# A change to a kernel

A Trainium2 kernel in raw Bass. Each change is traced through the code before it is run; then its result is given, and at the end why.

## The inputs

From the reference program:

~~~python
kernel_name = 'mk_adaln_attn_ffn_d2_seqx_r8_a56a9b'
~~~

The reference program's inputs, by name, type and shape:

~~~text
x: float32 [4, 256, 128]
cond_512: float32 [4, 64]
itok_BxS_0_999: int32 [4, 256]
itok_BxS_0_4: int32 [4, 256]
cond_64: float32 [4, 64]
fside_Bx32_0: float32 [4, 32]
mask_BxS_ik0: int32 [4, 256]
L0_cond_W_dec: float32 [64, 3870]
L0_cond_b_dec: float32 [3870]
L0_cond_V: float32 [30, 128]
L0_attn_Wq: float32 [128, 128]
L0_attn_bq: float32 [128]
L0_attn_Wk: float32 [128, 128]
L0_attn_bk: float32 [128]
L0_attn_Wv: float32 [128, 128]
L0_attn_bv: float32 [128]
L0_attn_Wproj: float32 [16, 128]
L0_attn_log_bandwidth: float32 [16]
L0_cond2_pw_g: float32 [125, 128]
L0_cond2_pw_b: float32 [125, 128]
L0_cond2_cp_g: float32 [5, 128]
L0_cond2_cp_b: float32 [5, 128]
L0_cond2_tm_g: float32 [5, 128]
L0_cond2_tm_b: float32 [5, 128]
L0_cond2_ms_g: float32 [3, 128]
L0_cond2_ms_b: float32 [3, 128]
L0_cond2_mem_W1: float32 [64, 128]
L0_cond2_mem_b1: float32 [128]
L0_cond2_mem_W2: float32 [128, 128]
L0_cond2_mem_b2: float32 [128]
L0_cond2_mem_g: float32 [128]
L0_cond2_mem_be: float32 [128]
L0_cond2_noi_W1: float32 [64, 128]
L0_cond2_noi_b1: float32 [128]
L0_cond2_noi_W2: float32 [128, 128]
L0_cond2_noi_b2: float32 [128]
L0_cond2_noi_g: float32 [128]
L0_cond2_noi_be: float32 [128]
L0_cond2_res_W1: float32 [32, 128]
L0_cond2_res_b1: float32 [128]
L0_cond2_res_W2: float32 [128, 128]
L0_cond2_res_b2: float32 [128]
L0_cond2_res_g: float32 [128]
L0_cond2_res_be: float32 [128]
L0_cond2_int_W1: float32 [768, 128]
L0_cond2_int_b1: float32 [128]
L0_cond2_int_W2: float32 [128, 128]
L0_cond2_int_b2: float32 [128]
L0_cond2_int_g: float32 [128]
L0_cond2_int_be: float32 [128]
L0_cond2_aw: float32 [6]
L0_ffn_W_in: float32 [128, 512]
L0_ffn_b_in: float32 [512]
L0_ffn_W_out: float32 [512, 128]
L0_ffn_b_out: float32 [128]
L1_cond_weight: float32 [128, 128]
L1_cond_bias: float32 [128]
L1_cond_affine_w: float32 [128, 64]
L1_cond_affine_b: float32 [128]
L1_attn_Wq: float32 [128, 128]
L1_attn_bq: float32 [128]
L1_attn_Wk: float32 [128, 128]
L1_attn_bk: float32 [128]
L1_attn_Wv: float32 [128, 128]
L1_attn_bv: float32 [128]
L1_attn_Wp: float32 [128, 128]
L1_attn_bp: float32 [128]
L1_attn_lambda_q1: float32 [8, 1, 8]
L1_attn_lambda_k1: float32 [8, 1, 8]
L1_attn_lambda_q2: float32 [8, 1, 8]
L1_attn_lambda_k2: float32 [8, 1, 8]
L1_cond2_k_aff_w: float32 [128, 64]
L1_cond2_k_aff_b: float32 [128]
L1_cond2_k_w: float32 [128, 128]
L1_cond2_k_b: float32 [128]
L1_cond2_o_aff_w: float32 [128, 64]
L1_cond2_o_aff_b: float32 [128]
L1_cond2_o_w: float32 [128, 128]
L1_cond2_o_b: float32 [128]
L1_ffn_wqkv: float32 [2, 128, 1536]
L1_ffn_q_scale: float32 [2, 64]
L1_ffn_k_scale: float32 [2, 64]
L1_ffn_wo: float32 [2, 512, 128]
L1_ffn_ln_g: float32 [2, 128]
L1_ffn_ln_b: float32 [2, 128]
L1_ffn_w1: float32 [2, 128, 682]
L1_ffn_b1: float32 [2, 682]
L1_ffn_w2: float32 [2, 341, 128]
L1_ffn_b2: float32 [2, 128]
~~~

## The kernel

This version passes the check below. Parts that the changes do not touch are left out, as marked.

~~~python
from contextlib import ExitStack
import numpy as np
import concourse.bass as bass
from concourse import mybir
F32 = mybir.dt.float32
BF16 = mybir.dt.bfloat16
I32 = mybir.dt.int32
ALU = mybir.AluOpType
ACT = mybir.ActivationFunctionType
AX = mybir.AxisListType
P = 128
B, S = 4, 256
TOK = B * S
NT = TOK // P
H = 16
HD = P // H
KDEC = 30
BANK = 512
DEPTH = 2
LH, LD = 8, 64
WIN = 64
FF = 512
HID = P * 4 * 2 // 3
GT = (HID + P - 1) // P
# ... lines 25 to 28 left out
PACKS = [
# ... lines 30 to 35 left out
    + [("st_b1", 3), ("st_b2", 3), ("st_g", 3), ("st_be", 3)]
    + [("pw", 2 * P), ("cp", 2 * P), ("tm", 2 * P), ("ms", 2 * P), ("iota", 1)]
# ... lines 38 to 44 stand in the diff
     ] * DEPTH + [[("cosq", S), ("sinq", S), ("cosk", S), ("sink", S), ("pair", 2)]]
ROPE = len(PACKS) - 1
LAYER0 = ROPE - DEPTH
def pack_columns():
    at, widths = {}, []
# ... lines 50 to 53 left out
            c += width
        widths.append(c)
# ... lines 56 to 62 stand in the diff
            "prepared_pe": ("st_hidden", "st_out", "st_mean", "st_var", "int_bias_product", "win_q_product",
                            "style_product", "demod_product"),
            "prepared_act": ("bw_exp", "bw_ln", "w6_exp", "st_exp", "st_ln", "st_rstd", "lam_exp"),
# ... lines 66 to 71 stand in the diff
        def sem(name):
            name = place[name][0] if name in place else name
            if name not in sems:
                sems[name] = ctx.enter_context(nc.semaphore(name))
            return sems[name]
        def prepared(step):
            return sem(step), place[step][1]
        def sb(name, shape, dt=F32):
            return ctx.enter_context(nc.sbuf_tensor(name, shape, dt))
        arena = sb("arena", [P, ARENA])
        def at(first, count, rows=P):
            return arena[0:rows, first:first + count]
        wt = [at(12 * TOK, WIDTHS[0])] + [sb(f"pack{n}_sb", [P, WIDTHS[n]]) for n in range(1, len(PACKS))]
        def w(name, layer=None, rows=P):
            if layer is not None:
                n = LAYER0 + layer
            else:
                n = next(n for n in range(len(PACKS)) if (n, name) in COLS)
            c, width = COLS[n, name]
            return wt[n][0:rows, c:c + width]
        ps = ctx.enter_context(nc.psum_tensor("ps", [P, 8 * BANK], F32))
        def banks(first, count=2):
            return ps[:, first * BANK:(first + count) * BANK]
        halves = [slice(0, BANK), slice(BANK, TOK)]
        tile = [slice(t * P, (t + 1) * P) for t in range(NT)]
        bat = [slice(b * S, (b + 1) * S) for b in range(B)]
        x1T = sb("x1T", [P, TOK])
        x2T = sb("x2T", [P, TOK])
        x3T = sb("x3T", [P, TOK])
        fT = x1T
        idt = w("ident")
        meanm = w("mean")
# ... lines 104 to 110 stand in the diff
            return sm[0:rows, used[0] - n:used[0]]
        def rep(ap, shape):
            return ap.to_broadcast(shape)
        mm = nc.tensor.matmul
        links = [0]
        def chained(dve):
            def link(ins):
                links[0] += 1
                ins.then_inc(sem("dve_chain"), 1)
                dve.wait_ge(sem("dve_chain"), links[0])
# ... lines 121 to 133 left out
            pe.wait_ge(sem("u_ready"), 2)
# ... lines 135 to 149 left out
                              ALU.add).then_inc(sem("u_ready"), 1)
        def act_decode(act):
            act.wait_ge(sem("u_ready"), 2)
# ... lines 153 to 161 left out
        sel_bf = sb("sel_bf", [96, H], BF16)
        qT, kT = at(2 * TOK, TOK), at(3 * TOK, TOK)
        v_tok = at(4 * TOK, TOK)
        z_all, z_rest = at(5 * TOK, TOK, 96), at(6 * TOK, TOK, 96)
# ... lines 166 to 169 left out
        z_parts = sb("z_parts", [96, TOK], BF16)
# ... lines 171 to 174 left out
        BY_ACT = 6
# ... lines 176 to 179 left out
        def pe_bump(pe, before):
            for n in range(2):
                pe.wait_ge(sem("h_ready"), n + 1)
                if n == 0:
                    pe.wait_ge(sem("u_ready"), 2)
# ... lines 185 to 187 left out
                mm(banks(2)[:, halves[n]], w("wk"), hT[:, halves[n]], start=True, stop=True).then_inc(sem("k_product"), 1)
# ... lines 189 to 201 left out
            for t in range(NT):
                nc.tensor.transpose(banks(2, 1)[:, t * H:(t + 1) * H], zk_raw[:, tile[t]],
                                    idt[0:H, 0:H]).then_inc(sem("zk_product"), 1)
# ... lines 205 to 211 stand in the diff
                if h >= 2:
                    pe.wait_ge(sem("bump_act"), BY_ACT * (h - 1))
                    pe.wait_ge(sem("bump_dve"), (8 - BY_ACT) * (h - 1))
                one_head = rep(sel_bf[:, h:h + 1], [96, P])
# ... lines 216 to 219 left out
            def average(h):
                pe.wait_ge(sem("bump_ready"), h + 1)
                if h == 0:
                    pe.wait_ge(sem("demod_ln"), 3)
                    pe.wait_ge(*prepared("int_bias"))
# ... lines 225 to 245 left out
        def act_bump_main(act, before):
# ... lines 247 to 252 left out
            for h in range(H):
# ... lines 254 to 258 left out
                for b, jt in CHUNKS[:BY_ACT]:
                    act.activation(bump[h % 2][:, (2 * b + jt) * S:(2 * b + jt + 1) * S],
                                   zq_of(h, b), ACT.Abs,
                                   bias=zk_neg[:, (2 * b + jt) * H + h:(2 * b + jt) * H + h + 1]
                                   ).then_inc(sem("bump_act"), 1)
        def dve_bump(dve):
# ... lines 265 to 274 left out
            dve.wait_ge(*prepared("bw_ln"))
            link(dve.tensor_tensor(bw_tmp[2], bw_tmp[2], bw_tmp[0], ALU.add))
            link(dve.reciprocal(inv_bw, bw_tmp[2]))
        def dve_bump_main(dve, before):
# ... lines 279 to 284 left out
            dve.tensor_tensor(v_tok.rearrange("p (t c) -> p t c", t=NT),
                              banks(6).rearrange("p (t c) -> p t c", t=NT),
                              rep(w("bv").unsqueeze(1), [P, NT, P]), ALU.add).then_inc(sem("v_ready"), 1)
            for x in range(2):
                dve.wait_ge(sem("z_product"), x + 1)
                dve.tensor_copy(z_pair[:, x * P:(x + 1) * P], banks(x, 1)[:, 0:P]).then_inc(sem("z_pair_ready"), 1)
# ... lines 291 to 305 stand in the diff
                              rep(inv_bw[:, 1:1 + H].unsqueeze(1), [P, NT, H]), ALU.mult).then_inc(sem("zk_ready"), 1)
# ... lines 307 to 309 left out
            for h in range(H):
# ... lines 311 to 315 left out
                for b, jt in CHUNKS[BY_ACT:]:
                    dve.tensor_scalar(bump[h % 2][:, (2 * b + jt) * S:(2 * b + jt + 1) * S],
                                      zq_of(h, b),
                                      zk[:, (2 * b + jt) * H + h:(2 * b + jt) * H + h + 1], None,
                                      ALU.subtract).then_inc(sem("bump_dve"), 1)
                dve.wait_ge(sem("bump_dve"), (8 - BY_ACT) * (h + 1))
                part = bump[h % 2][:, BY_ACT * S:8 * S].bitcast(I32)
# ... lines 323 to 329 left out
            dve.tensor_tensor(x1T[:], banks(0), x_in, ALU.add).then_inc(sem("x1_ready"), 1)
# ... lines 331 to 337 left out
        def act_norm(act, u):
            for n in range(2):
                act.wait_ge(sem("ln_centred"), 2 * u + n + 1)
                act.activation(ln_s[:, halves[n]], ln_c[:, halves[n]], ACT.Square).then_inc(sem("ln_square"), 1)
            for n in range(2):
                act.wait_ge(sem("ln_var"), 2 * u + n + 1)
                act.activation(ln_n[:, halves[n]], banks(2)[:, halves[n]], ACT.Ln, bias=eps_ln).then_inc(sem("ln_log"), 1)
                act.wait_ge(sem("ln_log"), 2 * u + n + 1)
                act.activation(ln_s[:, halves[n]], ln_n[:, halves[n]], ACT.Exp, scale=-0.5).then_inc(sem("ln_rstd"), 1)
        def dve_norm(dve, u, src, dst, name):
            for n in range(2):
                dve.wait_ge(sem("ln_mean"), 2 * u + n + 1)
                dve.tensor_tensor(ln_c[:, halves[n]], src[:, halves[n]], banks(0)[:, halves[n]],
                                  ALU.subtract).then_inc(sem("ln_centred"), 1)
            for n in range(2):
                dve.wait_ge(sem("ln_rstd"), 2 * u + n + 1)
                dve.wait_ge(sem("ln_centred"), 2 * u + n + 1)
# ... lines 355 to 357 left out
        ids_i = at(8 * TOK, 3 * TOK).bitcast(I32)
# ... lines 359 to 365 stand in the diff
        int_w = at(19 * TOK, 6 * P)
        int_mnr = at(20 * TOK, P)
        int_bias = small(B)
# ... lines 369 to 372 left out
        def pe_states(pe):
# ... lines 374 to 380 left out
            pe.wait_ge(*prepared("st_act"))
# ... lines 382 to 404 left out
        def dve_states(dve):
# ... lines 406 to 438 left out
            dve.wait_ge(*prepared("int_bias_product"))
# ... lines 440 to 446 left out
        def pe_adaln(pe):
            def gather(i):
# ... lines 449 to 451 left out
                for part in range(2):
                    for n in range(2):
                        last = mm(banks(4 + 2 * part)[:, halves[n]], w(name, rows=rows)[:, part * P:(part + 1) * P],
# ... lines 455 to 461 stand in the diff
            gather(1)
# ... lines 463 to 466 left out
            pe.wait_ge(sem("ln_centred"), 4)
            parts = [(int_mnr, x1T, None), (int_w[:, P:2 * P], tn, "t_norm_ready"),
                     (int_w[:, 5 * P:6 * P], sn, "s_norm_ready"), (int_w[:, 0:P], h2, "h2_ready")]
            for i, (wi, src, ready) in enumerate(parts):
                if ready:
                    pe.wait_ge(sem(ready), 1)
                for n in range(2):
                    last = mm(banks(0)[:, halves[n]], wi, src[:, halves[n]], start=(i == 0), stop=(i == 3),
                              skip_group_check=True)
            last.then_inc(sem("int_product"), 1)
# ... lines 477 to 483 left out
        def act_adaln(act):
            act_norm(act, 0)
            act_norm(act, 1)
            act.wait_ge(sem("int_product"), 1)
            act.wait_ge(*prepared("int_bias"))
            for b in range(B):
                act.activation(zmid[:, bat[b]], banks(0)[:, bat[b]], ACT.Silu,
                               bias=int_bias[:, b:b + 1]).then_inc(sem("int_act"), 1)
            for n in range(2):
                act.wait_ge(sem("int_product2"), n + 1)
                act.activation(z2[:, halves[n]], banks(2)[:, halves[n]], ACT.Identity,
                               bias=w("int_b2")).then_inc(sem("z2_ready"), 1)
            act_norm(act, 2)
        def dve_adaln(dve):
# ... lines 498 to 510 left out
            dve_norm(dve, 2, z2, cT, "c_norm")
            dve.wait_ge(sem("c_norm"), 2)
            dve.tensor_scalar(cT, cT, w("int_g"), w("int_be"), ALU.mult, ALU.add).then_inc(sem("c_ready"), 1)
# ... lines 514 to 520 stand in the diff
        amax = small(1 + NF)
        amax_one, amax_row = small(1, 1), small(1, 1)
        q_scale = [small(3), small(3)]
# ... lines 524 to 527 left out
        def dve_quantise_weights(dve):
            link = chained(dve)
            wi, wo = (w(k).rearrange("p (f c) -> p f c", f=NF) for k in ("win_T", "wout"))
            dve.tensor_copy(ident_bf[:], idt).then_inc(sem("ident_bf_ready"), 1)
# ... lines 532 to 544 left out
                last = dve.tensor_scalar(wout_sim[:, tile[f]], w("wout")[:, tile[f]], wout_scale[:, f:f + 1],
                                         ROUND, ALU.mult, ALU.add)
# ... lines 547 to 622 left out
                                     ALU.add).then_inc(sem("x2_ready"), 1)
# ... lines 624 to 637 left out
            last.then_inc(sem("demod_product"), 1)
        def act_modulation(act):
            act.wait_ge(*prepared("demod_product"))
            for i in range(3):
                act.activation(demod_ln[i], banks(6, 1)[:, 16 + i * B:16 + (i + 1) * B], ACT.Ln,
                               bias=eps_mod).then_inc(sem("demod_ln"), 1)
# ... lines 644 to 667 left out
        def dve_modulated(dve, i, first, dst, name):
            for b in range(B):
# ... lines 670 to 763 stand in the diff
            for n in range(2):
# ... lines 765 to 782 stand in the diff
        def dve_lambda(dve):
# ... lines 784 to 786 left out
            link(dve.tensor_reduce(lam_s, lam_p.rearrange("p (h d) -> p h d", d=HD), AX.X, ALU.add))
            dve.tensor_scalar(lam_s, lam_s, 5.0, None, ALU.min).then_inc(sem("lam_sum"), 1)
            dve.wait_ge(*prepared("lam_exp"))
# ... lines 790 to 828 stand in the diff
                                     ALU.add).then_inc(sem("cat_ready"), 1)
            dve.wait_ge(sem("diff_product"), 2)
            dve.scalar_tensor_tensor(x3T[:], banks(2), w("apb"), x2T[:], ALU.add, ALU.add).then_inc(sem("x3_ready"), 1)
# ... lines 832 to 838 left out
        g_m, g_den = small(NT * H), small(NT * H)
        g_av = [at((9 + i) * TOK, TOK) for i in range(4)]
# ... lines 841 to 849 stand in the diff
            for d in range(H):
# ... lines 851 to 857 left out
        def act_token(act):
            act.wait_ge(sem("kx_T"), 1)
            src = banks(2).rearrange("p (t h c) -> p t h c", t=NT, h=H)
            act.activation(kxv[:, :, 0:H, :], src, ACT.Copy).then_inc(sem("kx_ready"), 1)
            act.activation(kxv[:, :, H:HX, :], src[:, :, 0:H - 1, :], ACT.Copy).then_inc(sem("kx_ready"), 1)
            act.wait_ge(sem("g_scores"), HALF + 1)
# ... lines 864 to 870 stand in the diff
        def pool_token(pool):
            pool.wait_ge(sem("kx_ready"), 2)
            for d in range(HALF + 1):
                if d >= 2:
# ... lines 875 to 881 stand in the diff
            if d >= 4:
# ... lines 883 to 886 left out
        def dve_token(dve):
# ... lines 888 to 899 left out
            dve.tensor_tensor(s3, s3, rep(g_m.unsqueeze(2), [P, NT * H, H]), ALU.subtract).then_inc(sem("g_shifted"), 1)
            dve.wait_ge(sem("g_exp"), 1)
# ... lines 902 to 908 stand in the diff
            dve.wait_ge(sem("o_product"), 1)
            dve_modulated(dve, 2, 0, fT, "f_ready")
# ... lines 911 to 939 left out
        def dve_shift(dve, dst, src, name):
            first, rest, _ = shifted(dst)
# ... lines 942 to 954 left out
                    last = mm(banks(6, 1)[:, t * H + 2 * j:t * H + 2 * j + 2], l_sq[j % 2][:, tile[t]], w("pair"),
                              start=True, stop=True)
# ... lines 957 to 996 left out
            def scores(u):
                t, hg = LUNITS[u]
                if u >= 2:
                    pe.wait_ge(sem("l_probs_ready"), lu + u - 1)
                n = KEYS if t % 2 else P
                k0 = (t + 1) * P - n
                for i in range(4):
                    j, half = 2 * hg + i // 2, i % 2
                    o = (2 * (u % 2) + half) * BANK + (i // 2) * KEYS
                    mm(ps[:, o:o + n], qkT[j][64 * half:64 * half + 64, tile[t]],
                       qkT[4 + j][64 * half:64 * half + 64, k0:k0 + n], start=True, stop=False,
                       tile_position=(64 * half, 0), skip_group_check=True)
                    last = mm(ps[:, o:o + n], ident_bf[:], tri_sb[:, KEYS - n:KEYS], start=False, stop=True,
                              skip_group_check=True)
                last.then_inc(sem("l_scores"), 1)
            def turn(u):
                pe.wait_ge(sem("l_probs_ready"), lu + u + 1)
                if lu + u >= 1:
                    pe.wait_ge(sem("l_probsT_ready"), 2 * (lu + u))
                for i in range(4):
                    for c in range(2):
                        last = nc.tensor.transpose(banks(4)[:, (2 * i + c) * P:(2 * i + c + 1) * P],
                                                   l_probs[u % 2][:, (2 * i + c) * P:(2 * i + c + 1) * P], idt)
                last.then_inc(sem("l_turned"), 1)
            def values(u):
                t, hg = LUNITS[u]
                pe.wait_ge(sem("l_probsT_ready"), 2 * (lu + u) + 2)
                if lu + u >= 2:
                    pe.wait_ge(sem("lo_ready"), lu + u - 1)
                for i in range(4):
                    o = (6 + u % 2) * BANK + i * LD
                    h = 4 * hg + i
                    pt = l_probsT[u % 2]
                    if t % 2:
                        mm(ps[:, o:o + LD], pt[:, 2 * i * P:(2 * i + 1) * P],
                           v_l[:, (t - 1) * FF + h * LD:(t - 1) * FF + (h + 1) * LD], start=True, stop=False)
                    last = mm(ps[:, o:o + LD], pt[:, (2 * i + 1) * P:(2 * i + 2) * P],
                              v_l[:, t * FF + h * LD:t * FF + (h + 1) * LD], start=(t % 2 == 0), stop=True)
                last.then_inc(sem("l_values"), 1)
# ... lines 1036 to 1082 left out
        def act_local(act, l):
# ... lines 1084 to 1089 left out
            for t in range(NT):
                act.wait_ge(sem("v_l_product"), NT * l + t + 1)
                act.activation(v_l[:, t * FF:(t + 1) * FF], banks(7 if t % 2 == 0 else 0, 1),
                               ACT.Copy).then_inc(sem("v_l_ready"), 1)
            act.wait_ge(sem("ss_ready"), l + 1)
            act.activation(rn, ss, ACT.Sqrt).then_inc(sem("norm_root"), 1)
# ... lines 1096 to 1102 stand in the diff
                if u < 2:
                    pass
                for i in range(4):
                    o = (2 * (u % 2) + i % 2) * BANK + (i // 2) * KEYS
                    h = 4 * hg + i
                    last = act.activation(l_probs[u % 2][:, (2 * i + 2) * P - n:(2 * i + 2) * P], ps[:, o:o + n], ACT.Exp,
                                          bias=l_bias[u % 2][:, i:i + 1], scale=rq8[:, t * LH + h:t * LH + h + 1],
# ... lines 1110 to 1112 left out
                act.activation(l_probsT[u % 2][:, 0:BANK], banks(4, 1), ACT.Copy).then_inc(sem("l_probsT_ready"), 1)
            for j in range(1, 4, 2):
                act.wait_ge(sem("lo_T"), 4 * l + j + 1)
                act.wait_ge(sem("loT_ready"), 4 * l + j)
                act.activation(loT[j], banks(2 * (j % 2)), ACT.Copy).then_inc(sem("loT_ready"), 1)
            act_norm(act, 3 + l)
            for i in range(GT):
# ... lines 1120 to 1122 left out
                act.activation(gate[i % 2], banks(4 * (i % 2) + 2), ACT.Gelu,
                               bias=w("b1", l)[:, GT + i:GT + i + 1]).then_inc(sem("gate_ready"), 1)
# ... lines 1125 to 1129 left out
        def dve_local(dve, l):
            link = chained(dve)
# ... lines 1132 to 1138 stand in the diff
            dve.wait_ge(sem("rope_ready"), 4 * l + 4)
            for j in range(8):
                cos, sin = (rep(rope[l][:, i * S:(i + 1) * S].unsqueeze(1), [P, B, S]) for i in ((0, 1) if j < 4 else (2, 3)))
# ... lines 1142 to 1152 left out
            dve.reciprocal(rn, rn).then_inc(sem("rn_ready"), 1)
# ... lines 1154 to 1217 left out
        def sync_scores(sp):
# ... lines 1219 to 1221 left out
            sp.wait_ge(sem("z_stored"), 16)
            sp.wait_ge(sem("z_cleared"), 1)
# ... lines 1224 to 1232 left out
        def _(sp):
            for n in range(len(PACKS)):
                sp.dma_start(wt[n][:, :], packs[n]).then_inc(sem(f"load{n}"), 16)
                if n == 2:
                    for i, a in enumerate(ids):
                        sp.dma_start(ids_i[:, i * TOK:(i + 1) * TOK], a.partition_broadcast(P)).then_inc(sem("load_ids"), 16)
# ... lines 1239 to 1244 stand in the diff
        @block.gpsimd
        def _(pool):
            pool.memset(zq_raw, 0.0).then_inc(sem("z_cleared"), 1)
# ... lines 1248 to 1254 stand in the diff
        @block.tensor
# ... lines 1256 to 1287 left out
def tables():
    half = np.arange(0, LD, 2, dtype=np.float32)
# ... lines 1290 to 1294 left out
    scale = np.concatenate([base[None, :].astype(np.float64) ** power[:, None]] * 2, axis=1)
# ... lines 1296 to 1298 left out
    return {k: np.tile(v.T, (2, 1)).astype(np.float32) for k, v in got.items()}
def kernel(**inputs):
    import concourse.bacc as bacc
    from concourse.bass_utils import run_bass_kernel_spmd
    a = {k: np.asarray(v) for k, v in inputs.items()}
    def col(v):
# ... lines 1305 to 1314 stand in the diff
        out[:v.shape[0]] = v
        return out.reshape(n, P, -1).transpose(1, 0, 2).reshape(P, -1)
# ... lines 1317 to 1328 left out
    for part in range(3):
        logbw[32 * part:32 * part + H, 0] = a["L0_attn_log_bandwidth"]
        sel[32 * part:32 * part + H] = np.eye(H)
# ... lines 1332 to 1339 stand in the diff
        "wq": a["L0_attn_Wq"].T, "wk": a["L0_attn_Wk"].T, "wv": a["L0_attn_Wv"].T,
        "bq": col(a["L0_attn_bq"]), "bk": col(a["L0_attn_bk"]), "bv": row(a["L0_attn_bv"]),
        "wproj": wproj, "same_head": np.repeat(np.eye(H, dtype=np.float32), HD, axis=0), "logbw": logbw, "sel": sel,
        "ident": np.eye(P, dtype=np.float32), "mean": np.full((P, P), 1.0 / P, np.float32), "small": small,
        "ones_row": np.ones((1, P), np.float32),
        "cond64": a["cond_64"].T, "fside": a["fside_Bx32_0"].T, "aw": row(cond2["aw"]),
        "iota": col(np.arange(P, dtype=np.float32)),
# ... lines 1347 to 1354 stand in the diff
        "mc_b": col(a["L1_cond_bias"]),
        "pair": np.repeat(np.eye(2, dtype=np.float32), LD, axis=0),
# ... lines 1357 to 1359 left out
        for k, src, turn in (("wT", "w", 1), ("affT", "aff_w", 1), ("affb", "aff_b", 0), ("b", "b", 0)):
# ... lines 1361 to 1370 left out
    for l in range(DEPTH):
        f = {k[len("L1_ffn_"):]: v[l] for k, v in a.items() if k.startswith("L1_ffn_")}
        layers.append({
# ... lines 1374 to 1376 left out
            "qs": np.tile(col(f["q_scale"]), (2, 1)), "ks": np.tile(col(f["k_scale"]), (2, 1)),
            "qsr": np.tile(col(f["q_scale"]), (2, 1)), "ksr": np.tile(col(f["k_scale"]), (2, 1)),
# ... lines 1379 to 1391 left out
    for k, name in (("ids_pw", "itok_BxS_0_999"), ("ids_tm", "itok_BxS_0_4"), ("ids_ms", "mask_BxS_ik0")):
        arrays[k] = a[name].reshape(TOK)
    nc = bacc.Bacc("TRN2", target_bir_lowering=False, num_devices=1)
    aps = {k: nc.dram_tensor(k, v.shape, mybir.dt.from_np(v.dtype), kind="ExternalInput").ap()
# ... lines 1396 to 1401 stand in the diff
~~~

## The check

Each version is built for the chip and then run in the instruction-level simulator with its race detector on. The run must end, and the outputs must be finite and agree with the reference within bounds. A version can fail by a data race, a semaphore race, a deadlock, NaN or inf, wrong values, a read of memory that it has not written, or a refusal by the build. The simulator fills memory that was never written with NaN and refuses most reads of bytes that still belong to an earlier tile.

## Change 1, to the kernel above

~~~diff
--- before.py
+++ after.py
@@ -38,7 +38,7 @@
     + [("int_W1", 6 * P), ("int_W2", P), ("int_b1", 1), ("int_b2", 1), ("int_g", 1), ("int_be", 1)]
     + [("win_T", FF), ("b_in", FF // P), ("wout", FF), ("b_out", 1)],
     [(f"m{n}_{k}", c) for n in "cko" for k, c in (("wT", P), ("affT", P), ("affb", 1), ("b", 1))]
-    + [("aq", 4 * P), ("ak", 4 * P), ("aqb", 4), ("akb", 4), ("av", P), ("avb", P), ("ap", P), ("apb", 1),
+    + [("aq", P), ("ak", P), ("aqb", 1), ("akb", 1), ("av", P), ("avb", P), ("ap", P), ("apb", 1),
        ("lam", 4 * 64)],
 ] + [[("qkv", 12 * P), ("qrot", 4 * P), ("krot", 4 * P), ("wo", 4 * P), ("w1", 2 * GT * P), ("b1", 2 * GT),
       ("w2", GT * P), ("b2", 1), ("qs", 1), ("ks", 1), ("qsr", 1), ("ksr", 1), ("lng", 1), ("lnb", 1)]
@@ -56,7 +56,7 @@
     return at, widths
 COLS, WIDTHS = pack_columns()
 ARENA = 23 * TOK
-def build_program(nc, packs, ids, tri, z_dram, out):
+def build_program(nc, packs, ids, tri, z_dram, qk_dram, out):
     ctx = ExitStack()
     with ctx:
         PREPARATIONS = {
@@ -66,6 +66,9 @@
             "prepared_dve": ("bw_abs", "sel_ready", "bw_one", "w6_shift", "st_x", "int_w_ready", "st_act", "st_y",
                              "st_sq", "st_ready", "int_bias", "ident_bf_ready", "win_q_ready", "wout_ready",
                              "win_qT_ready", "style2_ready", "lam_sum"),
+            "passed_dve": ("x1_ready", "x2_ready", "y_raw", "y_ready", "av_ready", "max_wide_ready",
+                           "m_parts_ready", "cat_ready", "x3_ready", "kxT_ready", "g_shifted", "g_weights",
+                           "f_ready"),
         }
         place = {step: (group, n + 1) for group, steps in PREPARATIONS.items() for n, step in enumerate(steps)}
         sems = {}
@@ -104,7 +107,7 @@
         eps_ln, eps_mod, one_col = w("small")[:, 0:1], w("small")[:, 1:2], w("small")[:, 2:3]
         tri_sb = sb("tri_sb", [P, KEYS], BF16)
         ident_bf = sb("ident_bf", [P, P], BF16)
-        sm = sb("sm", [P, 1540])
+        sm = sb("sm", [P, 1800])
         used = [0]
         def small(n, rows=P):
             used[0] += n
@@ -205,7 +208,7 @@
             before(pe)
             def spread(h):
                 if h == 0:
-                    pe.wait_ge(sem("z_parts_ready"), 6)
+                    pe.wait_ge(sem("z_parts_ready"), 1)
                     pe.wait_ge(*prepared("sel_ready"))
                     pe.wait_ge(sem("zk_ready"), 2)
                     pe.wait_ge(sem("h_ready"), 2)
@@ -291,15 +294,8 @@
             dve.wait_ge(sem("zq_loaded"), 48)
             link(dve.tensor_scalar(z_all.rearrange("p (b h u) -> p b h u", b=B, h=H),
                                    zq_raw.rearrange("p (h b u) -> p b h u", b=B, h=H), inv_bw[0:96, 0:1], None, ALU.mult))
-            dve.tensor_copy(z_parts[:, :], z_all).then_inc(sem("z_parts_ready"), 1)
-            dve.wait_ge(sem("z_parts_ready"), 1)
-            dve.tensor_tensor(z_rest[32:64], z_all[32:64], z_parts[32:64, :], ALU.subtract)
-            link(dve.tensor_tensor(z_rest[64:96], z_all[64:96], z_parts[64:96, :], ALU.subtract))
-            dve.tensor_copy(z_parts[32:64, :], z_rest[32:64]).then_inc(sem("z_parts_ready"), 1)
+            split_parts(dve, link, z_all, z_rest)
             dve.tensor_copy(z_parts[64:96, :], z_rest[64:96]).then_inc(sem("z_parts_ready"), 1)
-            dve.wait_ge(sem("z_parts_ready"), 3)
-            link(dve.tensor_tensor(z_rest[64:96], z_rest[64:96], z_parts[64:96, :], ALU.subtract))
-            dve.tensor_copy(z_parts[64:96, :], z_rest[64:96]).then_inc(sem("z_parts_ready"), 3)
             dve.wait_ge(sem("zk_product"), NT)
             dve.tensor_tensor(zk.rearrange("p (t h) -> p t h", t=NT),
                               banks(2, 1)[:, 0:NT * H].rearrange("p (t h) -> p t h", t=NT),
@@ -359,7 +355,7 @@
         onehot = {"pw": at(16 * TOK, TOK), "tm": at(17 * TOK, TOK), "cp": at(17 * TOK, TOK), "ms": at(18 * TOK, TOK)}
         xn, h1, tn, sn, h2 = (at((3 + i) * TOK, TOK) for i in range(5))
         hn = at(8 * TOK, TOK)
-        zmid, z2, cT = at(9 * TOK, TOK), at(10 * TOK, TOK), at(11 * TOK, TOK)
+        zmid, z2, cT = at(9 * TOK, TOK), at(10 * TOK, TOK), at(22 * TOK, TOK)
         w6, w6_tmp = small(6), [small(6), small(6), small(1), small(1), small(1)]
         st_x, st_e, st_y = small(12), small(12), small(12)
         st_c, st_q, st_m = small(12), small(12), small(12)
@@ -455,7 +451,7 @@
                                   onehot[name][0:rows, halves[n]], start=True, stop=True)
                 last.then_inc(sem("gathered"), 1)
             pe.wait_ge(sem("onehots"), 3)
-            pe.wait_ge(sem("x1_ready"), 1)
+            pe.wait_ge(*prepared("x1_ready"))
             pe_norm(pe, 0, x1T)
             pe.wait_ge(*prepared("int_bias"))
             gather(0)
@@ -514,7 +510,7 @@
             dve.wait_ge(sem("c_ready"), 1)
         NF = FF // P
         win_r, win_max, win_scale, win_inv = at(21 * TOK, FF), small(NF), small(NF), small(NF)
-        wout_sim, wout_max, wout_scale = at(22 * TOK, FF), small(NF), small(NF)
+        wout_sim, wout_max, wout_scale = w("wout"), small(NF), small(NF)
         win_q = sb("win_q", [P, FF], BF16)
         win_qT = sb("win_qT", [P, FF], BF16)
         c_hi, c_lo = sb("c_hi", [P, TOK], BF16), sb("c_lo", [P, TOK], BF16)
@@ -670,94 +666,112 @@
                 last = dve.tensor_scalar(dst[:, bat[b]], banks(first)[:, bat[b]], demod[i][:, b:b + 1],
                                          w(f"m{MODS[i]}_b"), ALU.mult, ALU.add)
             last.then_inc(sem(name), 1)
-        yT = at(16 * TOK, TOK)
-        q_sp, k_sp = at(0, 4 * TOK), at(4 * TOK, 4 * TOK)
-        neg_max = at(12 * TOK, 4 * TOK)
-        v9 = at(19 * TOK, NT * H * (HD + 1))
-        v9v = v9[:, :].rearrange("p (t h c) -> p t h c", t=NT, h=H)
-        probs = [at((8 + i) * TOK, TOK) for i in range(4)]
-        o_tok, catT = at(18 * TOK, TOK), at(17 * TOK, TOK)
+        Q_PARTS, K_PARTS = (0, 0, 1, 1, 0, 2), (0, 1, 0, 1, 2, 0)
+        q_st = at(5 * TOK, 8 * TOK).bitcast(BF16)
+        k_st = at(13 * TOK, 8 * TOK).bitcast(BF16)
+        yT = at(21 * TOK, TOK)
+        qk32 = [at(0, TOK), at(TOK, TOK)]
+        qk_parts = [at(2 * TOK, 3 * TOK // 2).bitcast(BF16), at(7 * TOK // 2, 3 * TOK // 2).bitcast(BF16)]
+        probs = [at(i * TOK, TOK) for i in range(4)]
+        m_rest = at(21 * TOK, TOK, 96)
+        o_raw = [at(21 * TOK, TOK), at(22 * TOK, TOK)]
+        o_tok, catT = at(4 * TOK, TOK), at(5 * TOK, TOK)
+        v9 = wt[1][:, 0:NT * H * (HD + 1)]
+        v9v = v9.rearrange("p (t h c) -> p t h c", t=NT, h=H)
+        max_wide = wt[1][:, NT * H * (HD + 1):NT * H * (HD + 1) + NT * 96]
+        neg_max = small(NT * H)
         r_den = small(NT * H)
         lam_p, lam_s, lam_v = small(4 * HD * 4), small(2 * HD), small(2)
         def pool_clear(pool):
-            pool.wait_ge(sem("u_ready"), 2)
-            pool.memset(neg_max, 0.0).then_inc(sem("cleared"), 1)
             for n in range(2):
                 pool.memset(l_probs[n][:, :], 0.0).then_inc(sem("cleared"), 1)
-        def pool_clear_values(pool):
-            pool.wait_ge(sem("int_product"), 1)
-            pool.wait_ge(*prepared("demod_product"))
-            pool.memset(v9[:, :], 1.0).then_inc(sem("cleared"), 1)
+        def pool_clear_stacks(pool):
+            pool.wait_ge(*prepared("x1_ready"))
+            pool.memset(v9, 1.0).then_inc(sem("cleared"), 1)
+            pool.memset(max_wide, 0.0).then_inc(sem("cleared"), 1)
+            pool.wait_ge(sem("ln_centred"), 6)
+            pool.memset(q_st, 0.0).then_inc(sem("cleared"), 1)
+            pool.memset(k_st, 0.0).then_inc(sem("cleared"), 1)
         UNITS = [(b, g) for b in range(B) for g in range(4)]
         PAIRS = [(b, g, pair) for b, g in UNITS for pair in range(2)]
+        def stacked(st, h, first, count):
+            return st[:, h * TOK + first:h * TOK + first + count]
         def pe_diff(pe):
-            pe.wait_ge(sem("x2_ready"), 1)
+            pe.wait_ge(*prepared("x2_ready"))
             pe.wait_ge(sem("w_mod_ready"), 3)
             pe_modulated(pe, 0, 0, x2T, "y_product")
-            pe.wait_ge(sem("y_ready"), 1)
-            for g in range(4):
-                for i, (name, ready) in enumerate((("aq", "aq_ready"), ("ak", "ak_ready"))):
-                    if g:
-                        pe.wait_ge(sem(ready), g)
-                    for n in range(2):
-                        last = mm(banks(2 * i)[:, halves[n]], w(name)[:, tile[g]], yT[:, halves[n]], start=True, stop=True)
-                    last.then_inc(sem("aqk_product"), 1)
+            pe.wait_ge(*prepared("y_ready"))
+            for i, name in enumerate(("aq", "ak")):
+                for n in range(2):
+                    last = mm(banks(2 * i)[:, halves[n]], w(name), yT[:, halves[n]], start=True, stop=True)
+                last.then_inc(sem("aqk_product"), 1)
             for t in range(NT):
                 last = mm(banks(4)[:, tile[t]], yT[:, tile[t]], w("av"), start=True, stop=True)
             last.then_inc(sem("av_product"), 1)
-            pe.wait_ge(sem("av_ready"), 1)
-            pe.wait_ge(sem("aq_ready"), 4)
-            pe.wait_ge(sem("ak_ready"), 4)
+            pe.wait_ge(*prepared("av_ready"))
+            pe.wait_ge(sem("qk_split"), 6)
             for u, (b, g) in enumerate(UNITS):
+                if b % 2 == 0 and g == 0:
+                    pe.wait_ge(sem("stacked"), 16 * 12 * (b // 2 + 1))
                 if u >= 2:
                     pe.wait_ge(sem("neg_max"), u - 1)
-                for qt in range(2):
-                    for r in range(4):
+                for r in range(4):
+                    for qt in range(2):
                         c = (4 * (u % 2) + r) * BANK + qt * S
-                        last = mm(ps[:, c:c + S], q_sp[32 * r:32 * r + HD, g * TOK + b * S + qt * P:g * TOK + b * S + (qt + 1) * P],
-                                  k_sp[32 * r:32 * r + HD, g * TOK + b * S:g * TOK + (b + 1) * S], start=True, stop=True,
-                                  tile_position=(32 * r, 0))
+                        last = mm(ps[:, c:c + S], stacked(q_st, 4 * g + r, b * S + qt * P, P),
+                                  stacked(k_st, 4 * g + r, b * S, S), start=True, stop=True)
                 last.then_inc(sem("scores"), 1)
-            pe.wait_ge(sem("neg_max"), 16)
-            for g in range(4):
-                for t in range(NT):
-                    last = nc.tensor.transpose(banks(2 * g)[:, tile[t]], neg_max[:, (g * NT + t) * P:(g * NT + t + 1) * P], idt)
-                last.then_inc(sem("max_T"), 1)
+            pe.wait_ge(*prepared("max_wide_ready"))
+            for t in range(NT):
+                last = nc.tensor.transpose(banks(0)[0:96, tile[t]], max_wide[:, t * 96:(t + 1) * 96], idt)
+            last.then_inc(sem("max_T"), 1)
             def scores(u):
                 b, g, pair = PAIRS[u]
-                if u >= 3:
-                    pe.wait_ge(sem("probs_ready"), u - 2)
-                for kt in range(2):
-                    for x in range(2):
-                        r = 2 * pair + x
-                        c = (2 * (u % 3) + x) * BANK + kt * S
-                        last = mm(ps[:, c:c + S],
-                                  k_sp[32 * r:32 * r + HD + 1, g * TOK + b * S + kt * P:g * TOK + b * S + (kt + 1) * P],
-                                  q_sp[32 * r:32 * r + HD + 1, g * TOK + b * S:g * TOK + (b + 1) * S],
-                                  start=True, stop=True, tile_position=(32 * r, 0))
-                last.then_inc(sem("scores_T"), 1)
-            def values(u):
-                b, g, pair = PAIRS[u]
-                pe.wait_ge(sem("probs_ready"), u + 1)
-                if u % 8 == 0 and b >= 2:
-                    pe.wait_ge(sem("o_tok_ready"), b - 1)
+                if u >= 2:
+                    pe.wait_ge(sem("probs_ready"), u - 1)
                 for x in range(2):
                     h = 4 * g + 2 * pair + x
-                    for it in range(2):
-                        c = (6 + b % 2) * BANK + (it * H + h) * (HD + 1)
-                        for kt in range(2):
-                            last = mm(ps[:, c:c + HD + 1],
-                                      probs[u % 4][:, (2 * x + kt) * S + it * P:(2 * x + kt) * S + (it + 1) * P],
-                                      v9v[:, 2 * b + kt, h, :], start=(kt == 0), stop=(kt == 1))
+                    bank = banks(2 * (u % 2) + x, 1)
+                    for kt in range(2):
+                        mm(bank[:, kt * S:(kt + 1) * S], stacked(k_st, h, b * S + kt * P, P), stacked(q_st, h, b * S, S),
+                           start=(kt == 0), stop=False, skip_group_check=True)
+                    last = mm(bank.rearrange("p (k q) -> p k q", k=2), rep(sel_bf[:, h:h + 1], [96, P]),
+                              rep(z_parts[:, bat[b]].unsqueeze(1), [96, 2, S]), start=False, stop=True,
+                              skip_group_check=True)
+                last.then_inc(sem("scores_T"), 1)
+            def values(n):
+                b, g = UNITS[n]
+                pe.wait_ge(sem("probs_ready"), 2 * n + 2)
+                if n >= 2:
+                    pe.wait_ge(sem("o_raw_ready"), n - 1)
+                for kt in range(2):
+                    for r in range(4):
+                        last = mm(ps[32 * r:32 * r + HD + 1, (4 + n % 2) * BANK:(4 + n % 2) * BANK + S],
+                                  v9v[:, 2 * b + kt, 4 * g + r, :],
+                                  probs[(2 * n + r // 2) % 4][:, (2 * (r % 2) + kt) * S:(2 * (r % 2) + kt + 1) * S],
+                                  start=(kt == 0), stop=(kt == 1))
                 last.then_inc(sem("probs_used"), 1)
-            pe.wait_ge(sem("q_shifted"), 4)
+            def turn(b):
+                pe.wait_ge(sem("o_raw_ready"), 4 * b + 4)
+                if b:
+                    pe.wait_ge(sem("o_tok_ready"), b)
+                for it in range(2):
+                    for g in range(4):
+                        last = nc.tensor.transpose(banks(6)[:, (4 * it + g) * P:(4 * it + g + 1) * P],
+                                                   o_raw[b % 2][:, g * S + it * P:g * S + (it + 1) * P], idt)
+                last.then_inc(sem("o_turned"), 1)
+            pe.wait_ge(*prepared("m_parts_ready"))
             scores(0)
             scores(1)
-            for u in range(len(PAIRS)):
-                if u + 2 < len(PAIRS):
-                    scores(u + 2)
-                values(u)
-            pe.wait_ge(sem("cat_ready"), 1)
+            for n in range(16):
+                values(n)
+                if n < 15:
+                    scores(2 * n + 2)
+                    scores(2 * n + 3)
+                if n % 4 == 0 and n:
+                    turn(n // 4 - 1)
+            turn(3)
+            pe.wait_ge(*prepared("cat_ready"))
             for t in range(NT):
                 last = nc.tensor.transpose(banks(0)[:, tile[t]], o_tok[:, tile[t]], idt)
             last.then_inc(sem("cat_T"), 1)
@@ -765,18 +779,33 @@
                 pe.wait_ge(sem("catT_ready"), n + 1)
                 mm(banks(2)[:, halves[n]], w("ap"), catT[:, halves[n]], start=True, stop=True).then_inc(sem("diff_product"), 1)
         def act_diff(act):
-            for g in range(4):
-                act.wait_ge(sem("aqk_product"), 2 * g + 1)
-                act.activation(q_sp[:, g * TOK:(g + 1) * TOK], banks(0), ACT.Identity,
-                               bias=w("aqb")[:, g:g + 1]).then_inc(sem("aq_ready"), 1)
+            for i, bias in enumerate(("aqb", "akb")):
+                act.wait_ge(sem("aqk_product"), i + 1)
+                act.activation(qk32[i], banks(2 * i), ACT.Identity, bias=w(bias)).then_inc(sem("qk32_ready"), 1)
+                act.activation(qk_parts[i][:, 0:TOK], banks(2 * i), ACT.Identity, bias=w(bias)).then_inc(sem("qk_high"), 1)
+            for i in range(2):
+                act.wait_ge(sem("qk_rest"), i + 1)
+                act.activation(qk_parts[i][:, TOK:2 * TOK], qk32[i], ACT.Copy).then_inc(sem("qk_mid"), 1)
             for u in range(len(PAIRS)):
                 act.wait_ge(sem("scores_T"), u + 1)
                 if u >= 4:
-                    act.wait_ge(sem("probs_used"), u - 3)
-                act.activation(probs[u % 4], banks(2 * (u % 3)), ACT.Exp, scale=HD ** -0.5).then_inc(sem("probs_ready"), 1)
+                    act.wait_ge(sem("probs_used"), u // 2 - 1)
+                act.activation(probs[u % 4], banks(2 * (u % 2)), ACT.Exp, scale=HD ** -0.5).then_inc(sem("probs_ready"), 1)
             act.wait_ge(sem("cat_T"), 1)
             for n in range(2):
                 act.activation(catT[:, halves[n]], banks(0)[:, halves[n]], ACT.Copy).then_inc(sem("catT_ready"), 1)
+        def sync_stack(sp):
+            for i in range(2):
+                sp.wait_ge(sem("qk_split"), 3 * i + 3)
+                sp.dma_start(qk_dram[i], qk_parts[i]).then_inc(sem("qk_stored"), 16)
+            sp.wait_ge(sem("qk_stored"), 32)
+            sp.wait_ge(sem("cleared"), 6)
+            for half in range(2):
+                for i, (st, parts) in enumerate(((q_st, Q_PARTS), (k_st, K_PARTS))):
+                    src = qk_dram[i].rearrange("(h d) (n t) -> n d h t", d=HD, n=3)
+                    for row, part in enumerate(parts):
+                        sp.dma_start(st[row * HD:(row + 1) * HD].rearrange("p (h t) -> p h t", h=H)[:, :, halves[half]],
+                                     src[part][:, :, halves[half]]).then_inc(sem("stacked"), 16)
         def act_lambda(act):
             act.wait_ge(*prepared("lam_sum"))
             act.activation(lam_p[:, 0:16], lam_s, ACT.Exp).then_inc(sem("lam_exp"), 1)
@@ -790,39 +819,65 @@
             link(dve.tensor_tensor(lam_s[:, 0:8], lam_p[:, 8:16], lam_p[:, 0:8], ALU.subtract))
             link(dve.tensor_reduce(lam_v[:, 0:1], lam_s[:, 0:8], AX.X, ALU.add))
             link(dve.tensor_scalar(lam_v[:, 1:2], lam_v[:, 0:1], 0.125, -0.8, ALU.mult, ALU.add))
+        def split_parts(dve, link, src, rest):
+            link(dve.tensor_copy(z_parts[:, :], src))
+            dve.tensor_tensor(rest[32:64], src[32:64], z_parts[32:64, :], ALU.subtract)
+            link(dve.tensor_tensor(rest[64:96], src[64:96], z_parts[64:96, :], ALU.subtract))
+            dve.tensor_copy(z_parts[32:64, :], rest[32:64])
+            link(dve.tensor_copy(z_parts[64:96, :], rest[64:96]))
+            link(dve.tensor_tensor(rest[64:96], rest[64:96], z_parts[64:96, :], ALU.subtract))
+        def diff_output(dve, link, b):
+            dve.wait_ge(sem("o_turned"), b + 1)
+            acc = banks(6).rearrange("p (n c) -> p n c", c=32)
+            rd = r_den[:, 2 * b * H:2 * (b + 1) * H]
+            link(dve.reciprocal(rd, acc[:, :, HD]))
+            dve.tensor_tensor(o_tok[:, bat[b]].rearrange("p (h c) -> p h c", c=HD), acc[:, :, 0:HD],
+                              rep(rd.unsqueeze(2), [P, 2 * H, HD]), ALU.mult).then_inc(sem("o_tok_ready"), 1)
         def dve_diff(dve):
             link = chained(dve)
             dve.wait_ge(sem("y_product"), 1)
             dve.wait_ge(sem("demod_ready"), 3)
             dve_modulated(dve, 0, 0, yT, "y_raw")
-            dve.wait_ge(sem("y_raw"), 1)
+            dve.wait_ge(*prepared("y_raw"))
             dve.tensor_scalar(yT, yT, 256.0, -256.0, ALU.min, ALU.max).then_inc(sem("y_ready"), 1)
-            for g in range(4):
-                dve.wait_ge(sem("aqk_product"), 2 * g + 2)
-                dve.tensor_scalar(k_sp[:, g * TOK:(g + 1) * TOK], banks(2), w("akb")[:, g:g + 1], None,
-                                  ALU.add).then_inc(sem("ak_ready"), 1)
+            for i in range(2):
+                dve.wait_ge(sem("qk32_ready"), i + 1)
+                dve.wait_ge(sem("qk_high"), i + 1)
+                dve.tensor_tensor(qk32[i], qk32[i], qk_parts[i][:, 0:TOK], ALU.subtract).then_inc(sem("qk_rest"), 1)
+            for i in range(2):
+                dve.wait_ge(sem("qk_mid"), i + 1)
+                dve.wait_ge(sem("qk_rest"), i + 1)
+                dve.tensor_tensor(qk_parts[i][:, 2 * TOK:3 * TOK], qk32[i], qk_parts[i][:, TOK:2 * TOK],
+                                  ALU.subtract).then_inc(sem("qk_split"), 3)
             dve.wait_ge(sem("av_product"), 1)
-            dve.wait_ge(sem("cleared"), 4)
+            dve.wait_ge(sem("cleared"), 6)
             dve.tensor_tensor(v9v[:, :, :, 0:HD], banks(4).rearrange("p (t h c) -> p t h c", t=NT, h=H),
                               rep(w("avb").rearrange("p (h c) -> p h c", h=H).unsqueeze(1), [P, NT, H, HD]),
                               ALU.add).then_inc(sem("av_ready"), 1)
-            nm = neg_max.rearrange("p (g t r c) -> p g t r c", g=4, t=NT, r=4)
+            nm = neg_max.rearrange("p (t h) -> p h t", t=NT)
             for u, (b, g) in enumerate(UNITS):
                 dve.wait_ge(sem("scores"), u + 1)
-                dve.tensor_reduce(nm[:, g, 2 * b:2 * b + 2, :, HD].rearrange("p q r -> p r q"),
+                dve.tensor_reduce(nm[:, 4 * g:4 * g + 4, 2 * b:2 * b + 2],
                                   banks(4 * (u % 2), 4).rearrange("p (r q k) -> p r q k", r=4, q=2),
                                   AX.X, ALU.max, negate=True).then_inc(sem("neg_max"), 1)
-            for g in range(4):
-                dve.wait_ge(sem("max_T"), g + 1)
-                dve.tensor_tensor(q_sp[:, g * TOK:(g + 1) * TOK], q_sp[:, g * TOK:(g + 1) * TOK], banks(2 * g),
-                                  ALU.add).then_inc(sem("q_shifted"), 1)
-            for b in range(B):
-                dve.wait_ge(sem("probs_used"), 8 * (b + 1))
-                acc = banks(6 + b % 2, 1)[:, 0:2 * H * (HD + 1)].rearrange("p (h c) -> p h c", c=HD + 1)
-                rd = r_den[:, 2 * b * H:2 * (b + 1) * H]
-                link(dve.reciprocal(rd, acc[:, :, HD]))
-                dve.tensor_tensor(o_tok[:, bat[b]].rearrange("p (h c) -> p h c", c=HD), acc[:, :, 0:HD],
-                                  rep(rd.unsqueeze(2), [P, 2 * H, HD]), ALU.mult).then_inc(sem("o_tok_ready"), 1)
+            dve.wait_ge(sem("neg_max"), 16)
+            dve.tensor_copy(max_wide.rearrange("p (t n c) -> p t n c", t=NT, n=3)[:, :, :, 0:H],
+                            rep(neg_max.rearrange("p (t h) -> p t h", t=NT).unsqueeze(2),
+                                [P, NT, 3, H])).then_inc(sem("max_wide_ready"), 1)
+            dve.memset(ps[:, 4 * BANK:4 * BANK + S], 0.0)
+            dve.memset(ps[:, 5 * BANK:5 * BANK + S], 0.0)
+            dve.wait_ge(sem("max_T"), 1)
+            split_parts(dve, link, banks(0)[0:96, :], m_rest)
+            dve.tensor_copy(z_parts[64:96, :], m_rest[64:96]).then_inc(sem("m_parts_ready"), 1)
+            for n, (b, g) in enumerate(UNITS):
+                dve.wait_ge(sem("probs_used"), n + 1)
+                if g == 0 and b >= 2:
+                    dve.wait_ge(sem("o_turned"), b - 1)
+                dve.tensor_copy(o_raw[b % 2][:, g * S:(g + 1) * S],
+                                ps[:, (4 + n % 2) * BANK:(4 + n % 2) * BANK + S]).then_inc(sem("o_raw_ready"), 1)
+                if g == 0 and b:
+                    diff_output(dve, link, b - 1)
+            diff_output(dve, link, B - 1)
             dve.wait_ge(sem("o_tok_ready"), B)
             ov = o_tok.rearrange("p (t x c) -> p t x c", t=NT, x=2)
             dve.scalar_tensor_tensor(ov[:, :, 0, :], ov[:, :, 1, :], lam_v[:, 1:2], ov[:, :, 0, :], ALU.mult,
@@ -841,9 +896,9 @@
         g_oT = at(19 * TOK, TOK)
         HALF = H // 2
         def pe_token(pe):
-            pe.wait_ge(sem("x3_ready"), 1)
+            pe.wait_ge(*prepared("x3_ready"))
             pe_modulated(pe, 1, 0, x3T, "kx_product")
-            pe.wait_ge(sem("kxT_ready"), 1)
+            pe.wait_ge(*prepared("kxT_ready"))
             for t in range(NT):
                 last = nc.tensor.transpose(banks(2)[:, tile[t]], kxT[:, tile[t]], idt)
             last.then_inc(sem("kx_T"), 1)
@@ -864,7 +919,7 @@
             for d in range(HALF + 1, H):
                 act.activation(g_sv[:, :, 0:H - d, d], g_sv[:, :, d:H, H - d], ACT.Copy).then_inc(sem("g_mirror"), 1)
                 act.activation(g_sv[:, :, H - d:H, d], g_sv[:, :, 0:d, H - d], ACT.Copy).then_inc(sem("g_mirror"), 1)
-            act.wait_ge(sem("g_shifted"), 1)
+            act.wait_ge(*prepared("g_shifted"))
             act.activation(g_e, g_s, ACT.Exp, scale=HD ** -0.5).then_inc(sem("g_exp"), 1)
             act.wait_ge(sem("g_av_used"), H)
             act.activation(g_oT, banks(4), ACT.Copy).then_inc(sem("g_oT_ready"), 1)
@@ -875,7 +930,7 @@
                     pool.wait_ge(sem("g_scores"), d - 1)
                 pool.tensor_tensor(g_prod[d % 2].rearrange("p (t h c) -> p t h c", t=NT, h=H), kxv[:, :, 0:H, :],
                                    kxv[:, :, d:d + H, :], ALU.mult).then_inc(sem("g_product"), 1)
-            pool.wait_ge(sem("g_weights"), 1)
+            pool.wait_ge(*prepared("g_weights"))
             for d in range(2, H, 3):
                 token_values(pool, d, "g_av_pool")
         def token_values(eng, d, name):
@@ -902,7 +957,7 @@
             link(dve.tensor_reduce(g_m, e3, AX.X, ALU.add))
             link(dve.reciprocal(g_den, g_m))
             dve.tensor_tensor(e3, e3, rep(g_den.unsqueeze(2), [P, NT * H, H]), ALU.mult).then_inc(sem("g_weights"), 1)
-            dve.wait_ge(sem("g_weights"), 1)
+            dve.wait_ge(*prepared("g_weights"))
             for d in range(H):
                 if d % 3 != 2:
                     token_values(dve, d, "g_av_dve")
@@ -1096,7 +1151,7 @@
             for u, (t, hg) in enumerate(LUNITS):
                 n = KEYS if t % 2 else P
                 act.wait_ge(sem("l_bias_ready"), lu + u + 1)
-                act.wait_ge(sem("cleared"), 3)
+                act.wait_ge(sem("cleared"), 2)
                 if lu + u >= 2:
                     act.wait_ge(sem("l_turned"), lu + u - 1)
                     act.wait_ge(sem("lo_ready"), lu + u - 1)
@@ -1132,7 +1187,7 @@
             lu, l8 = l * NU, 8 * l
             src = fT
             if l == 0:
-                dve.wait_ge(sem("f_ready"), 1)
+                dve.wait_ge(*prepared("f_ready"))
             else:
                 dve.wait_ge(sem("f_out"), 1)
             dve_shift(dve, hs, src, "hs_ready")
@@ -1239,6 +1294,7 @@
                     sp.dma_start(tri_sb[:, :], tri).then_inc(sem("load_mask"), 16)
                 if n == 4:
                     sync_scores(sp)
+            sync_stack(sp)
             sp.wait_ge(sem("out_ready"), 1)
             sp.dma_start(out, x3T[:, :]).then_inc(sem("stored"), 16)
             sp.wait_ge(sem("stored"), 16)
@@ -1248,7 +1304,7 @@
             pool_onehots(pool)
             pool_clear(pool)
             pool_rope(pool)
-            pool_clear_values(pool)
+            pool_clear_stacks(pool)
             pool_token(pool)
             for l in range(DEPTH):
                 pool_local(pool, l)
@@ -1305,10 +1361,6 @@
         return v.reshape(-1, 1)
     def row(v):
         return np.tile(v.reshape(1, -1), (P, 1))
-    def spread_heads(v):
-        out = np.zeros(v.shape[:-1] + (4, 4, 32), np.float32)
-        out[..., 0:HD] = v.reshape(v.shape[:-1] + (4, 4, HD))
-        return out.reshape(v.shape[:-1] + (4 * P,))
     def by_tile(v):
         n = -(-v.shape[0] // P)
         out = np.zeros((n * P, v.shape[1]), np.float32)
@@ -1332,8 +1384,6 @@
     small = np.zeros((P, 8), np.float32)
     small[:, 0], small[:, 1], small[:, 2:] = 1e-5, 1e-8, 1.0
     cond2 = {k[len("L0_cond2_"):]: v for k, v in a.items() if k.startswith("L0_cond2_")}
-    akb = spread_heads(a["L1_attn_bk"]).reshape(4, P).T.copy()
-    akb[HD::32] = 1.0
     named = {
         "cond": a["cond_512"].T, "cond512": a["cond_512"].T, "wdec": wdec.transpose(0, 2, 1).reshape(64, -1), "bdec": bdec[:P],
         "bdec_last": col(bdec[P]), "x": a["x"].reshape(TOK, P).T, "vdec": a["L0_cond_V"],
@@ -1347,8 +1397,7 @@
         "int_W1": by_tile(cond2["int_W1"]), "int_W2": cond2["int_W2"],
         "win_T": by_tile(a["L0_ffn_W_in"].T), "b_in": by_tile(col(a["L0_ffn_b_in"])),
         "wout": by_tile(a["L0_ffn_W_out"]), "b_out": col(a["L0_ffn_b_out"]),
-        "aq": spread_heads(a["L1_attn_Wq"].T), "ak": spread_heads(a["L1_attn_Wk"].T),
-        "aqb": spread_heads(a["L1_attn_bq"]).reshape(4, P).T, "akb": akb,
+        "aq": a["L1_attn_Wq"].T, "ak": a["L1_attn_Wk"].T, "aqb": col(a["L1_attn_bq"]), "akb": col(a["L1_attn_bk"]),
         "av": a["L1_attn_Wv"].T, "avb": row(a["L1_attn_bv"]), "ap": a["L1_attn_Wp"].T, "apb": col(a["L1_attn_bp"]),
         "lam": row(np.concatenate([a[f"L1_attn_lambda_{k}"].reshape(-1) for k in ("q1", "k1", "q2", "k2")])),
         "mc_wT": a["L1_cond_weight"].T, "mc_affT": a["L1_cond_affine_w"].T, "mc_affb": col(a["L1_cond_affine_b"]),
@@ -1396,6 +1445,7 @@
            for k, v in arrays.items()}
     out = nc.dram_tensor("out", (P, TOK), F32, kind="ExternalOutput").ap()
     build_program(nc, [aps[f"pack{n}"] for n in range(len(PACKS))], [aps[k] for k in ("ids_pw", "ids_tm", "ids_ms")],
-                  aps["mask"], nc.dram_tensor("z_scratch", (2 * P, P), F32, kind="Internal").ap(), out)
+                  aps["mask"], nc.dram_tensor("z_scratch", (2 * P, P), F32, kind="Internal").ap(),
+                  nc.dram_tensor("qk_scratch", (2, P, 3 * TOK), BF16, kind="Internal").ap(), out)
     got = run_bass_kernel_spmd(nc, [arrays], core_ids=[0]).results[0]["out"]
     return np.ascontiguousarray(got.T).reshape(B, S, P)
~~~

### Trace

1. Hunks in order.
 - `aq`, `ak`, `aqb`, `akb` shrink to `P`, `P`, 1 and 1 columns.
 - `build_program` gains `qk_dram`.
 - Group `passed_dve` maps 13 steps to one semaphore.
 - `sm` grows from 1540 to 1800 columns.
 - The `z_parts_ready` wait drops from 6 to 1, with `split_parts` in place of inline lines.
 - `cT` moves to 22*TOK; `wout_sim` becomes `w("wout")`.
 - Differential attention is rebuilt with `q_st`, `k_st`, `qk32`, `qk_parts`, `o_raw`, `v9` and `max_wide` in `wt[1]`, and `neg_max` in `sm`.
 - `sync_stack` is new: 2 stores and 24 loads through DRAM, on `qk_stored` and `stacked`.
 - Renamed waits, `cleared` at 2, `pool_clear_stacks`, host arrays and a DRAM scratch tensor follow.

2. `passed_dve`. Order: x1 1, x2 2, y_raw 3, y_ready 4, av 5, max_wide 6, m_parts 7, cat 8, x3 9, kxT 10, g_shifted 11, g_weights 12, f 13. Could one step count twice or come early? Each printed producer is a DVE instruction with increment 1, and the printed DVE order agrees: `y_raw`, `y_ready`, `av_ready`, `max_wide_ready`, `m_parts_ready`, `cat_ready`, `x3_ready`. The queue is strict FIFO. The `kxT_ready` producer is left out; its old wait was 1. Closed for what is printed.

3. `z_parts_ready` at 1. `split_parts` writes all 96 rows, subtracts rows 32:64 and 64:96, copies the middle part, links, subtracts again. The caller copies rows 64:96 and increments once. Rows 32:64 are written by an unlinked copy; the next copy carries `link`, and the final increment is on a later DVE instruction. The high, middle and low parts equal the old ones. PE waits for 1, the total. Closed.

4. Projection and split. ACT writes `qk32[0]` (qk32_ready 1) and the high part (qk_high 1), then the same for i=1. DVE waits for both, subtracts in place, qk_rest 1 then 2. ACT copies the middle part, qk_mid. DVE waits for qk_mid and qk_rest and writes the low part, `then_inc(sem("qk_split"), 3)`: values 3, 6. SP waits for `3 * i + 3`, that is 3 and 6. The `qk_stored` wait of 32 is the full total of two stores. No cycle and no early pass.

5. Stack shapes. `q_st` is 8*TOK fp32 columns, so 16*TOK bf16 columns, one TOK per head. A load writes 8 partitions, 16 heads, 512 tokens; the source `src[part]` is [8, 16, 1024] sliced to 512. Six row blocks fill rows 0..47; the Pool memset zeroes the rest. The six (Q part, K part) products are hi·hi, hi·mid, mid·hi, mid·mid, hi·lo, lo·hi. `cleared` reaches 2 + 2 + 2 = 6 before any load. Values and initialisation close.

6. `stacked`. SP issues half 0 (12 DMAs), then half 1 (12 DMAs), all `.then_inc(sem("stacked"), 16)`, with no wait between halves. PE runs

 `if b % 2 == 0 and g == 0: pe.wait_ge(sem("stacked"), 16 * 12 * (b // 2 + 1))`

 At u=0 the threshold is 192; at u=8 it is 384. Does 192 mean that half 0 has landed? Half 1 is issued without any dependence on half 0's count or on PE's score pass, so all 24 DMAs can be in flight while PE waits for 192. The total possible is 384, and any increments adding to 192 meet the wait.

7. What orders those increments? SP issues on HWDGE. The Trainium skill's DMA page says completion is not FIFO per issuing engine, and warns that two DMAs in flight on one semaphore can let a threshold pass before the earlier one has landed. It also says that HWDGE takes k from the slowest non-size-1 dims and that the sequencer writes 16 − k at once. The slowest dim here is 8 on both sides, so k = 8 and each load posts 8 immediately. Over 24 loads that is 24 × 8 = 192: the threshold itself, with no data needed. So half 1 can satisfy half 0's wait, and PE may read `stacked(q_st, 0, 0, P)` while a row block is still being written. The `qk_stored`, `load{n}` and `z_stored` waits printed use full totals of what has been issued, so they do not share this. This is a finding: a wait met by different increments.

8. First score pass. u uses banks 4*(u%2)+r; u=2 waits for neg_max 1, u=15 for 14. DVE reduces to `nm[:, 4g:4g+4, 2b:2b+2]` with (r, q), matching (r, q, k). `max_wide` copies to columns 0..15 of three 32-wide groups; 16..31 stay zero. The transposes fill 96 rows of banks 0–1. `split_parts` reads one PSUM input per instruction. Closed.

9. Second pass. In each bank kt=0 starts and clears the bits; kt=1 goes to the other half with start False and overwrites; the broadcast matmul over both halves then adds the negated maximum. u=2 waits for probs_ready 1; ACT u=4 waits for probs_used 1, u=31 for 14, which frees pair 27. Slots modulo 4 agree. Closed.

10. Values. Outputs go to partitions 32r..32r+8 of bank 4 or 5, four different quadrants, so the start flags do not clear one another. DVE zeroed the other rows of those banks before `m_parts_ready`, so the full-height copy reads written data. The output start partitions 0, 32, 64 and 96 name column tiles that the Trainium skill's tensor engine page allows. No explicit position is passed for them; whether the builder derives it is not shown, so a small refusal risk stays open.

11. Turns. After values(4), PE turns batch 0, needing o_raw_ready 4. DVE at n=4 copies, then waits for o_turned 1, which PE reaches because values(4) needs only o_raw_ready 3. At n=8 `o_raw[0]` is rewritten after o_turned 1. turn(3) needs o_raw_ready 16 and o_tok_ready 3, given at n=12. No cycle.

12. Arena overlaps. `probs` covers `qk32` and the parts; the stores finished before the loads that PE waited for. `catT` at 5*TOK overwrites `q_st` after PE's last score. Pool clears 5..21*TOK after `ln_centred` 6. The placement of `ln_c`, the FFN buffers and the columns of `wt[1]` is left out and decides that part; no verdict rests on it. `sm` grows by 260 columns against one new 128-column `neg_max`.

13. Weighing. Printed dataflow, banks and counts hold. The fault that needs no unseen line is step 6: a half-way wait on a semaphore that 24 concurrent DMAs increment. A detector of semaphore races should meet it at the first score wait, before a resulting stale read of `q_st` or `k_st` counts as a data race. If the checker treated one queue's DMAs as ordered, the version could pass.

Verdict before the run: it fails with a semaphore race (chance of passing: 27 in 100).

### Result

The version failed with a semaphore race.

~~~text
SemaphoreRace: PE (I-833) waits for semaphore $118 stacked >= 192, which can be met by SP (I-81) (incremented it to 16), SP (I-82) (incremented it to 32), SP (I-83) (incremented it to 48), SP (I-84) (incremented it to 64), SP (I-85) (incremented it to 80), SP (I-86) (incremented it to 96), SP (I-87) (incremented it to 112), SP (I-88) (incremented it to 128), SP (I-89) (incremented it to 144), SP (I-90) (incremented it to 160), SP (I-91) (incremented it to 176), SP (I-92) (incremented it to 192) and also by SP (I-87) (incremented it to 112), SP (I-88) (incremented it to 128), SP (I-89) (incremented it to 144), SP (I-90) (incremented it to 160), SP (I-91) (incremented it to 176), SP (I-92) (incremented it to 192), SP (I-93) (incremented it to 208), SP (I-94) (incremented it to 224), SP (I-95) (incremented it to 240), SP (I-96) (incremented it to 256), SP (I-97) (incremented it to 272), SP 
~~~

## Trying a fix

Steps 6 and 7 found it. PE's wait `stacked >= 192` can be met by SP I-81 to I-92, half 0, or by a mix with I-93 onward, half 1; the message is cut there. Half 1 must be issued after half 0's count, which needs no extra semaphore.

~~~diff
--- before.py
+++ after.py
@@ -802,4 +802,6 @@
             sp.wait_ge(sem("cleared"), 6)
             for half in range(2):
+                if half:
+                    sp.wait_ge(sem("stacked"), 16 * 12 * half)
                 for i, (st, parts) in enumerate(((q_st, Q_PARTS), (k_st, K_PARTS))):
                     src = qk_dram[i].rearrange("(h d) (n t) -> n d h t", d=HD, n=3)
~~~

SP issues half 1 only at `stacked` 192, when just 12 loads exist, so every later increment follows the ones PE counts. The total stays 384, and half 1 can still run beside the scores of batches 0 and 1. SP's wait depends on nothing from PE, so no cycle forms. The remaining risk is a second fault that this one hid: left-out arena overlaps with Pool's clears, or the column tiles of `values`. Chance of passing: 80 in 100.

The patched version passed the check.

The run confirms that the wait of 192 no longer races and that the check finds no second fault; the patched version was not run on a chip. The try says that SP's wait depends on nothing from PE. It does depend on PE, since the loads follow `qk_split` and so `aqk_product`, but only on work that PE does before its own wait on `stacked`, so no cycle forms. The patch cures the fault but adds more order than needed: half 1 cannot be in flight beside half 0. A semaphore per half, in `sync_stack` and at PE's wait, would keep that overlap.

## Why change 1 failed

When the increments that it counts come from DMAs in flight, a wait for at least a count is safe only if each increment that it does not count is ordered after the wait or after the increments that it counts. The half-1 loads were ordered after neither. The Trainium skill's DMA page gives the reason: completion is not FIFO per issuing engine. Before the change no DMA fed these scores; PE waited for 4 on `aq_ready` and on `ak_ready`, the full totals of ACT's and DVE's writes.

A chip would likely be harmed too: by that page's account the early increments of all 24 loads can reach the threshold without any data. PE could then read Pool's zeros or partly loaded rows in `q_st` and `k_st` (not run).

The trace in hindsight. The forecast was right, and steps 6 and 7, which decide it, hold. Two side remarks are wrong. Step 7 speaks of printed waits on `load{n}`, and none is printed; the store behind `z_stored` is left out too, so its full total was not checked. Step 12 says that `probs` covers the parts, but `probs` ends at 4*TOK and `qk_parts[1]` runs to 5*TOK, so its last TOK columns lie under `o_tok`; the ordering by the stores still holds there. The result settles step 13's doubt: the checker does not treat the increments of these DMAs on one queue as ordered. Step 10's refusal doubt is settled as well, since the failing version was built and the patched version passed with those matmuls. Step 2 rested in part on the left-out `kxT_ready` producer, and step 12 on left-out placements; the patched version leaves both unchanged and passed.

To carry over. When a change issues several batches of DMAs on one semaphore with no wait between them, check that every wait equals the total of all increments that can be in flight by then, or leaves out only increments ordered after the wait or after those that it counts; without such an order a partial threshold does not name a batch, even on one issuing queue.
